# A change to a kernel

A Trainium2 kernel in raw Bass. Each change is traced through the code before it is run; then its result is given, and at the end why.

## The inputs

From the reference program:

~~~python
kernel_name = 'mk_prb_d2_jaxref_r8_2f1d19'
~~~

The reference program's inputs, by name, type and shape:

~~~text
L0_attn_x: float32 [8, 512, 128]
L0_attn_Wq: float32 [128, 128]
L0_attn_bq: float32 [128]
L0_attn_Wk: float32 [2, 128, 128]
L0_attn_bk: float32 [2, 128]
L0_attn_Wv: float32 [2, 128, 128]
L0_attn_bv: float32 [2, 128]
L0_attn_Wo: float32 [128, 128]
L0_attn_bo: float32 [128]
L0_attn_ln_g: float32 [128]
L0_attn_ln_b: float32 [128]
L0_ffn_router_w: float32 [8, 128]
L0_ffn_router_b: float32 [8]
L0_ffn_expert_w: float32 [8, 128, 128]
L0_ffn_expert_b: float32 [8, 128]
L1_attn_wq: float32 [128, 128]
L1_attn_wk: float32 [128, 128]
L1_attn_wv: float32 [128, 128]
L1_attn_wgq: float32 [128, 64]
L1_attn_wgk: float32 [128, 64]
L1_attn_wgv: float32 [128, 64]
L1_attn_r_out_w: float32 [64, 128]
L1_attn_gate_local_w: float32 [16, 8]
L1_attn_gate_remote_w: float32 [16, 8]
L1_attn_w_out: float32 [128, 128]
L1_ffn_gate_w: float32 [8, 128]
L1_ffn_w1: float32 [8, 128, 512]
L1_ffn_b1: float32 [8, 512]
L1_ffn_w2: float32 [8, 512, 128]
L1_ffn_b2: float32 [8, 128]
~~~

## The kernel

This version passes the check below. Parts that the changes do not touch are left out, as marked.

~~~python
from contextlib import ExitStack
import concourse.bass as bass
from concourse import mybir
F32 = mybir.dt.float32
BF16 = mybir.dt.bfloat16
I32 = mybir.dt.int32
ALU = mybir.AluOpType
ACT = mybir.ActivationFunctionType
AX = mybir.AxisListType.X
P = 128
EPS = 1e-5
NEG = -1e30
BAD_ROW = 1 << 20
class Chain:
    def __init__(self, eng, sem):
        self.eng, self.sem, self.n = eng, sem, 0
    def after(self, ins):
        ins.then_inc(self.sem, 1)
        self.n += 1
    def sync(self):
        self.eng.wait_ge(self.sem, self.n)
    def link(self, ins):
        self.after(ins)
        self.sync()
    def restart(self):
        self.sync()
        self.eng.sem_clear(self.sem)
        self.n = 0
def build(nc, d, out, sorted0, sorted1, ydram):
    B, S, C = d["L0_attn_x"].shape
    E = d["L0_ffn_router_w"].shape[0]
    F = d["L1_ffn_w1"].shape[2]
    NK = d["L0_attn_Wk"].shape[0]
    LAT = d["L1_attn_wgq"].shape[1]
    H, LH, HD, W, NL = 16, 8, 8, 32, 64
    T = S // P
# ... lines 37 to 41 left out
    NB = S // W
# ... lines 43 to 50 left out
    with ctx:
        def sb(name, shape, dt=F32):
            return ctx.enter_context(nc.sbuf_tensor(name, shape, dt))
        def sem(name):
            return ctx.enter_context(nc.semaphore(name))
# ... lines 56 to 66 left out
        ident = sb("ident", [P, P])
        onesb = sb("onesb", [P, 512], BF16)
        lower = sb("lower", [P, P], BF16)
        block1 = sb("block1", [P, H])
        bmask = sb("bmask", [P, H, HD])
# ... lines 72 to 79 left out
        wqT = sb("wqT", [C, C])
        wkT = sb("wkT", [C, NK * C])
        wvT = sb("wvT", [C, NK, C])
        wog = sb("wog", [C, C])
# ... lines 84 to 86 left out
        bv_bc = sb("bv_bc", [P, NK, C])
# ... lines 88 to 94 left out
        b3 = sb("b3", [3, 3 * C], BF16)
# ... lines 96 to 123 left out
        cmp_ = sb("cmp_", [P, NT1 * E])
# ... lines 125 to 130 left out
        mean = sb("mean", [P, NT])
        nq = sb("nq", [P, NT])
# ... lines 133 to 146 stand in the diff
        s_w = sem("s_w")
        s_w2 = sem("s_w2")
# ... lines 149 to 154 left out
        s_chain = sem("s_chain")
# ... lines 156 to 161 left out
        s_tp = sem("s_tp")
        s_xT = sem("s_xT")
        s_lg = sem("s_lg")
        s_cp = sem("s_cp")
        s_stat = sem("s_stat")
        s_root = sem("s_root")
        s_rt = sem("s_rt")
        s_rex = sem("s_rex")
        s_rps = sem("s_rps")
        s_slot = sem("s_slot")
# ... lines 172 to 180 stand in the diff
        start_views()
        raw = view(6 * C).rearrange("p (n c) -> p n c", n=6)
# ... lines 183 to 185 left out
        def load_list(eng, sem_, pairs):
            for dst, src in pairs:
                eng.dma_start(dst, src).then_inc(sem_, 16)
# ... lines 189 to 207 left out
        def late_loads(sp):
            def prefill(dst, sem_):
                v = dst.rearrange("(n p) c -> p n c", p=P)
                sp.dma_start(v, pre_row.unsqueeze(1).to_broadcast([P, dst.shape[0] // P, ROW])).then_inc(sem_, 16)
# ... lines 212 to 379 left out
        def norm_dve_rows(v, layer):
            with v.Fori(0, B // 2) as i:
                for r in range(2):
# ... lines 383 to 387 left out
                    for t in range(T):
                        xt = x_all[:, bass.ds(t0 + t, 1), :].rearrange("p a c -> p (a c)")
                        ins = v.tensor_scalar(xns[r][:, t, :], xt, mean[:, bass.ds(t0 + t, 1)],
# ... lines 391 to 407 left out
        s_lgu = sem("s_lgu")
        s_xT2 = sem("s_xT2")
# ... lines 410 to 439 left out
        def routing_dve(v, layer):
            ch = Chain(v, s_chain)
            nt = NT1 if layer else NT0
            for r in range(2):
                v.wait_ge(s_lgu, B * (layer + 1) + 2)
# ... lines 445 to 447 left out
            v.engine_nop().then_inc(s_rt, 1)
# ... lines 449 to 464 left out
            v.engine_nop().then_inc(s_rt, 1)
# ... lines 466 to 481 left out
                src, dst = dst, src
                step *= 2
# ... lines 484 to 489 stand in the diff
            ch.link(v.tensor_reduce(cnt[:, :], c3, AX, ALU.add))
            src2, dst2 = ends, endb
# ... lines 492 to 502 left out
            for c, m in ((0, m1), (1, m2))[:layer + 1]:
                ch.link(v.tensor_tensor(rc[:, :, :], rd[:, :, :], m[:, :, :], ALU.mult))
                ch.link(v.tensor_reduce(slotf[:, :], rc[:, :, :], AX, ALU.add))
                ch.link(v.tensor_copy(slot[:, c, :], slotf[:, :]))
            c4 = cmp_[:, 0:nt * E].rearrange("p (k e) -> p k e", e=E)
            ch.link(v.tensor_tensor(c4, kidx[:, 0:nt].unsqueeze(2).to_broadcast([P, nt, E]),
                                    src2[:, :].unsqueeze(1).to_broadcast([P, nt, E]), ALU.is_ge))
            ch.link(v.tensor_reduce(kexp[:, 0:nt], c4, AX, ALU.add))
            ch.link(v.tensor_scalar(expert[:, layer, 0:nt], kexp[:, 0:nt], float(E - 1), None, ALU.min))
# ... lines 512 to 521 stand in the diff
        def scatter_pool(g, layer, choice, dst):
            g.wait_ge(s_slot, layer + 1)
            g.wait_ge(s_cp, B * (layer + 1) + 2)
            g.wait_ge(s_pre[layer], 16)
            for t in range(NT):
# ... lines 527 to 740 stand in the diff
            with g.Fori(0, B) as b:
                xb = x_all[:, bass.ds(b * T, T), :]
                g.tensor_tensor(xb, xb, bo_bc[:, :].unsqueeze(1).to_broadcast([P, T, C]), ALU.add).then_inc(s_bo, 1)
        start_views()
        RING = 8
        f_x = [view(ROW) for _ in range(RING)]
        f_y = [view(C) for _ in range(RING)]
        f_xT = [view(P) for _ in range(2)]
        f_h = [view(F) for _ in range(2)]
# ... lines 750 to 756 stand in the diff
        def steps(eng, layer, lead, lag, step):
# ... lines 758 to 760 left out
            with eng.Fori(1, nt // RING - 1) as i:
# ... lines 762 to 771 left out
        def expert_of(eng, layer, k):
            return eng.value_load(expert[0:1, layer, bass.ds(k, 1)], min_val=0, max_val=E - 1)
        def ffn_sp(sp, layer, src):
            q = ffn_sems[layer]
            sv = src.rearrange("(n p) c -> p n c", p=P)
            def step(k, i, r):
                t = tile(layer, k, i, r, 0)
                if t:
# ... lines 780 to 788 stand in the diff
        def ffn_pe(pe, layer):
            q = ffn_sems[layer]
            def step(k, i, r):
                t = tile(layer, k, i, r, 1)
                if t:
                    n, u, rr = t
                    pe.wait_ge(q["ld"][rr], (u + 1) * 16)
                    pe.transpose(psum[:, rr % 2, 0:P], f_x[rr][:, 0:C], ident[:, :]).then_inc(q["xTp"], 1)
                t = tile(layer, k, i, r, 0)
                if t:
                    n, u, rr = t
                    e = expert_of(pe, layer, n)
                    pe.wait_ge(q["xT"], n + 1)
                    if layer:
                        pe.matmul(psum[:, 2 + rr % 2, :], f_xT[rr % 2],
                                  w1[:, bass.ds(e, 1), :].rearrange("p a f -> p (a f)"),
                                  start=True, stop=True).then_inc(q["hp"], 1)
                    else:
                        if not (isinstance(n, int) and n < 2):
                            pe.wait_ge(q["y"], n - 1)
                        pe.matmul(psum[:, 6 + rr % 2, 0:C], f_xT[rr % 2],
                                  weT[:, bass.ds(e, 1), :].rearrange("p a f -> p (a f)"),
                                  start=True, stop=True).then_inc(q["yp"], 1)
# ... lines 812 to 814 left out
                if t:
# ... lines 816 to 820 left out
                    mm.then_inc(q["hTp"], 1)
                t = tile(layer, k, i, r, -2)
                if t:
                    n, u, rr = t
                    e = expert_of(pe, layer, n)
                    pe.wait_ge(q["hT"], n + 1)
# ... lines 827 to 834 left out
        def ffn_act(act, layer):
            q = ffn_sems[layer]
            def step(k, i, r):
                t = tile(layer, k, i, r, 1)
                if t:
                    n, u, rr = t
                    act.wait_ge(q["xTp"], n + 1)
                    act.activation(f_xT[rr % 2], psum[:, rr % 2, 0:P], ACT.Copy).then_inc(q["xT"], 1)
                t = tile(layer, k, i, r, -1) if layer else None
                if t:
                    n, u, rr = t
                    act.wait_ge(q["hTp"], n + 1)
                    act.activation(f_hT[rr % 2], psum[:, 4 + rr % 2, :], ACT.Relu).then_inc(q["hT"], 1)
            steps(act, layer, 1, layer, step)
        def ffn_dve(v, layer):
            q = ffn_sems[layer]
            bias2 = b2_bc if layer else eb_bc
            def step(k, i, r):
                t = tile(layer, k, i, r, 0) if layer else None
                if t:
                    n, u, rr = t
                    e = expert_of(v, layer, n)
                    v.wait_ge(q["hp"], n + 1)
# ... lines 858 to 861 left out
                if t:
                    n, u, rr = t
                    e = expert_of(v, layer, n)
                    v.wait_ge(q["yp"], n + 1)
                    if not (isinstance(u, int) and u == 0):
                        v.wait_ge(q["sc"][rr], u * 16)
                    v.tensor_tensor(f_y[rr], psum[:, 6 + rr % 2, 0:C],
                                    bias2[:, bass.ds(e, 1), :].rearrange("p a f -> p (a f)"),
                                    ALU.add).then_inc(q["y"], 1)
            steps(v, layer, 0, 2 * layer, step)
        def ffn_pool(g, layer):
            q = ffn_sems[layer]
            def step(k, i, r):
                t = tile(layer, k, i, r, 0)
# ... lines 876 to 882 stand in the diff
            steps(g, layer, 0, 0, step)
        def ffn_scattered(eng, layer):
            for r in range(RING):
                eng.wait_ge(ffn_sems[layer]["sc"][r], 16 * ((NT1 if layer else NT0) // RING))
        def y0_loads(sp):
            ffn_scattered(sp, 0)
            for b in range(B):
# ... lines 890 to 894 left out
        XP = W + S
# ... lines 896 to 927 left out
        def use_counts(period, banks):
            seq = [(n, 0) for n in period if n in PROJ]
            for b in range(B):
                for n in period:
                    owner = b + (1 if n in PROJ else -1 if n in TAIL else 0)
                    if 0 <= owner < B:
                        seq.append((n, owner))
            seq += [(n, B - 1) for n in period if n in TAIL]
            seen, table = [0] * banks, {}
            for n, owner in seq:
                k = period.index(n) % banks
                seen[k] += 1
# ... lines 940 to 947 stand in the diff
        c_pfree = [sem(f"c_pfree{n}") for n in range(2)]
# ... lines 949 to 962 left out
        def attn1_init(g):
# ... lines 964 to 976 left out
            g.engine_nop().then_inc(c_init, 1)
        def attn1_loads(sp):
            sp.wait_ge(c_init, 1)
            for b in range(B):
                if b >= 2:
                    _, rdy, _, n = acc("gr", (b - 2, 0))
                    sp.wait_ge(rdy, n)
                    sp.wait_ge(c_xpr, b - 1)
                sp.dma_start(c_xT[b % 2][:, W:XP], xnT_all[:, b * S:(b + 1) * S]).then_inc(c_ld[b % 2], 16)
            for r in range(2):
                sp.wait_ge(c_ld[r], 16 * B // 2)
# ... lines 988 to 990 left out
        def attn1_pe(pe, prev, cur, nxt):
# ... lines 992 to 995 left out
            def project(name, bt):
# ... lines 997 to 999 left out
                xT = c_xT[r][:, W:XP]
# ... lines 1001 to 1022 left out
            def scores(u):
# ... lines 1024 to 1036 left out
                else:
                    t = u - 8
                    if t == 0:
                        pe.wait_ge(c_gqr, batch(cur) + 1)
                        pe.wait_ge(c_gkr, batch(cur) + 1)
# ... lines 1042 to 1046 left out
            def transposes(u, bt):
                if not bt:
                    return
                pe.wait_ge(c_pr, batch(bt) * U + (u + 1))
# ... lines 1051 to 1054 left out
            def values(u, bt):
                if not bt:
                    return
                pe.wait_ge(c_pTr, batch(bt) * U + (u + 1))
                if u in (0, 4, 8):
                    pe.wait_ge(c_vr[u // 4], batch(bt) + 1)
# ... lines 1061 to 1072 left out
            def local_out(hf):
                pe.wait_ge(c_zr, batch(cur) * 8 + (4 * hf + 4))
# ... lines 1075 to 1079 left out
            def tail(name):
                if not prev:
                    return
# ... lines 1083 to 1089 stand in the diff
                    pe.wait_ge(c_rTr, batch(prev) + 1)
                    o, rdy = begin(acc("remo", prev))
                    mm = pe.matmul(o, rout[:, :], c_rT, start=True, stop=True)
                else:
                    pe.wait_ge(c_cbr, batch(prev) + 1)
                    o, rdy = begin(acc("out", prev))
# ... lines 1096 to 1119 left out
        def attn1_act(act, prev, cur, nxt):
# ... lines 1121 to 1124 left out
            def queries(heads):
                o, free = bank(acc("Q", nxt))
                for h in heads:
                    ins = act.activation(c_q[:, :, h, :], o.rearrange("p (n q) -> p n q", n=NB), ACT.Copy,
                                         scale=head_m[:, h:h + 1])
                if G - 1 in heads:
                    ins.then_inc(free, 1)
            def keys(groups):
                o, free = bank(acc("K", nxt))
                for g in groups:
                    ins = act.activation(c_kz[:, g, W:XP], o, ACT.Copy, scale=row_m[:, g:g + 1])
# ... lines 1136 to 1145 left out
            def window_values(hf, bt):
                o, free = bank(acc(f"V{hf}", bt))
                ov = o.rearrange("p (j g e) -> p j g e", j=4, g=G)
                for bb in range(2):
                    row = slice(64 * bb, 64 * bb + 64)
                    ins = act.activation(c_v[row, 4 * hf:4 * hf + 4, :, bb, 0:W], ov[row, :, :, :], ACT.Copy)
# ... lines 1152 to 1159 left out
            def latent_values():
                o, free = bank(acc("GV", cur))
                ov = o[:, 0:LAT].rearrange("p (j b e) -> p j b e", j=LH // 2, b=2)
                for bb in range(2):
                    row = slice(64 * bb, 64 * bb + 64)
                    ins = act.activation(c_gv[row, :, bb, 0:HD], ov[row, :, bb, :], ACT.Copy)
# ... lines 1166 to 1211 left out
        def attn1_dve(v, prev, cur, nxt):
# ... lines 1213 to 1235 left out
            def onto_stream():
                o, free = bank(acc("out", prev))
                xb = x_all[:, bass.ds(batch(prev) * T, T), :]
                v.tensor_tensor(xb, xb, o.rearrange("p (t c) -> p t c", t=T), ALU.add).then_inc(free, 1)
            def normalise(u, bt):
# ... lines 1241 to 1246 left out
                if u < 8:
# ... lines 1248 to 1253 left out
                    v.wait_ge(c_zr, batch(bt) * 8 + (u + 1))
                    v.sem_inc(ofree, 1)
                else:
                    v.tensor_tensor(c_rem[:, u - 8, :].rearrange("p (h e) -> p h e", h=LH), ov[:, :, 0:HD],
                                    c_rs.unsqueeze(2).to_broadcast([P, LH, HD]), ALU.mult).then_inc(ofree, 1)
                    v.wait_ge(ofree, o_bank(u, bt)[3] + 1)
            def gated(hf, bt):
                if hf == 0:
                    v.wait_ge(c_tr_, batch(bt) + 1)
                o, free = bank(acc(f"loc{hf}", bt))
                h2 = slice(hf * S // 2, (hf + 1) * S // 2)
                v.scalar_tensor_tensor(out=c_lg[:, h2], in0=c_tl[:, h2], scalar=1.0,
                                       in1=o[:, 0:S // 2], op0=ALU.add, op1=ALU.mult).then_inc(free, 1)
# ... lines 1267 to 1269 left out
            for s in range(U):
                if cur:
# ... lines 1272 to 1274 left out
                    if s >= 2:
                        v.wait_ge(c_pr, batch(cur) * U + (s - 1))
                    v.tensor_tensor(c_sx[s % 2].rearrange("p (n j) -> p n j", n=8), sv,
                                    c_mx.unsqueeze(2).to_broadcast([P, 8, W2]), ALU.subtract).then_inc(c_sxr, 1)
                    v.wait_ge(c_sxr, batch(cur) * U + (s + 1))
                    v.sem_inc(free, 1)
# ... lines 1281 to 1289 left out
                normalise(*unit_at(s, 3, prev, cur))
                if s == 2 and prev:
                    v.sem_inc(c_remr, 1)
                if cur:
                    if s == 1:
# ... lines 1295 to 1300 stand in the diff
            stage(eng, None, (0, 0), (1, 0))
            with eng.Fori(0, B // 2 - 1) as i:
                stage(eng, (0, i), (1, i), (2, i))
                stage(eng, (1, i), (2, i), (3, i))
            stage(eng, (B - 2, 0), (B - 1, 0), None)
            stage(eng, (B - 1, 0), None, None)
# ... lines 1307 to 1324 left out
        def last_dve(v):
            ch = Chain(v, s_chain)
            with v.Fori(0, B // 2) as i:
                for r in range(2):
# ... lines 1329 to 1338 left out
                    v.sem_inc(z_x, 1)
                    ch.restart()
        def last_stores(act):
# ... lines 1342 to 1344 left out
            act.wait_ge(s_out, 16 * B)
        block = ctx.enter_context(nc.Block())
        @block.sync
        def _(sp):
# ... lines 1349 to 1351 left out
            for k in range(3):
                sp.dma_start(b3[k:k + 1, :], bparts[:, k, :]).then_inc(s_b3, 16)
# ... lines 1354 to 1359 stand in the diff
            sp.wait_ge(s_phase, 18)
            sp.wait_ge(s_sc, 16 * NT * 3)
            ffn_sp(sp, 1, sorted1)
            last_loads(sp)
        @block.gpsimd
        def _(g):
# ... lines 1366 to 1371 stand in the diff
            scatter_pool(g, 1, 0, sorted1)
            ids1(g)
# ... lines 1374 to 1376 left out
        def _(act):
            norm_act_root(act, 0)
            phase_end(act, 1)
# ... lines 1380 to 1386 stand in the diff
            norm_act_root(act, 1)
            norm_act(act, 1)
# ... lines 1389 to 1392 left out
            phase_end(act, 6)
            ffn_act(act, 1)
# ... lines 1395 to 1401 stand in the diff
            norm_dve_stats(v, 0)
            setup_dve(v)
            phase_end(v, 1)
            norm_dve_rows(v, 0)
            phase_end(v, 2)
# ... lines 1407 to 1417 stand in the diff
            routing_dve(v, 1)
            v.wait_ge(c_init, 1)
# ... lines 1420 to 1426 left out
        def _(pe):
            setup_pe(pe)
            phase_end(pe, 1)
            norm_pe(pe, 0)
            phase_end(pe, 2)
# ... lines 1432 to 1439 stand in the diff
            phase_end(pe, 5)
            routing_pe(pe, 1)
# ... lines 1442 to 1471 left out
~~~

## The check

Each version is built for the chip and then run in the instruction-level simulator with its race detector on. The run must end, and the outputs must be finite and agree with the reference within bounds. A version can fail by a data race, a semaphore race, a deadlock, NaN or inf, wrong values, a read of memory that it has not written, or a refusal by the build. The simulator fills memory that was never written with NaN and refuses most reads of bytes that still belong to an earlier tile. The race detector takes semaphore waits and drains, with what follows from them, as order. Queue order serves between TensorE's matmuls and transposes, except in the row-tile case below; on another engine it does not order a compute instruction's write after an earlier compute instruction's read, whatever the distance. It also counts as data races, when nothing orders them, two engines on one PSUM bank and 32-partition quadrant, reads included; two matmuls from different row tiles of one tiling mode into one bank and quadrant; and two Pool instructions in which different Q7 cores both read or both write the same 16 partitions, the cores being counted from each operand's start partition. A wait on an engine's compute instruction covers its earlier compute instructions. Most reads of SBUF or PSUM bytes last written under another tensor's name are refused, padding included.

## Change 1, to the kernel above

~~~diff
--- before.py
+++ after.py
@@ -133,14 +133,14 @@
         st4 = sb("st4", [P, T, 6])
         mv4 = sb("mv4", [P, T, 2])
         rstd = sb("rstd", [P, NT])
-        arena = sb("arena", [P, 20300])
+        arena = sb("arena", [P, 20620])
         at = [0]
         def start_views(n=0):
             at[0] = n
         def view(n, parts=P, dt=F32):
             a = arena[0:parts, at[0]:at[0] + n]
             at[0] += n
-            assert at[0] <= 20300, at[0]
+            assert at[0] <= 20620, at[0]
             return a if dt == F32 else a.bitcast(dt)
         psum = ctx.enter_context(nc.psum_tensor("psum", [P, 8, 512], F32))
         s_x = sem("s_x")
@@ -172,9 +172,9 @@
         s_sc = sem("s_sc")
         s_bo = sem("s_bo")
         s_out = sem("s_out")
-        s_alone = {e: sem(f"s_alone_{e}") for e in ("pe", "pool", "sp")}
-        def alone(eng, name):
-            eng.sem_inc(s_alone[name], 1)
+        s_alone = sem("s_alone")
+        def alone(eng):
+            eng.sem_inc(s_alone, 1)
         def phase_end(eng, n):
             eng.drain().then_inc(s_phase, 1)
             eng.wait_ge(s_phase, 3 * n)
@@ -484,6 +484,7 @@
             ch.link(v.tensor_copy(cnt[:, :], src[:, NT - 1, :]))
             ch.link(v.tensor_tensor(rd[:, :, :], src[:, :, :], tot, ALU.subtract))
             ch.link(v.tensor_tensor(rd[:, :, :], rd[:, :, :], before, ALU.add))
+            v.engine_nop().then_inc(s_rt, 1)
             c3 = cmp_[:, 0:E * NT].rearrange("p (e t) -> p e t", e=E)
             ch.link(v.tensor_tensor(c3, cnt[:, :].unsqueeze(2).to_broadcast([P, E, NT]),
                                     big_t[:, :].unsqueeze(1).to_broadcast([P, E, NT]), ALU.is_gt))
@@ -512,10 +513,10 @@
             ch.restart()
             v.engine_nop().then_inc(s_slot, 1)
         def routing_act(act, layer):
-            act.wait_ge(s_rt, 2 * layer + 1)
+            act.wait_ge(s_rt, 3 * layer + 1)
             act.activation(ex[:, :, :], ra[:, :, :], ACT.Exp).then_inc(s_rex, 1)
         def routing_pe(pe, layer):
-            pe.wait_ge(s_rt, 2 * layer + 2)
+            pe.wait_ge(s_rt, 3 * layer + 2)
             m = mb[:, :, :].rearrange("p t e -> p (t e)")
             pe.matmul(psum[:, 4, 0:NT * E], lower[:, :], m, start=True, stop=True)
             pe.matmul(psum[:, 5, 0:NT * E], onesb[:, 0:P], m, start=True, stop=True).then_inc(s_rps, 1)
@@ -527,214 +528,265 @@
                 g.indirect_dma_start(out=dst, out_offset=bass.IndirectOffsetOnAxis(ap=slot[:, choice, t:t + 1], axis=0),
                                      in_=xr_all[:, t, :], in_offset=None, bounds_check=dst.shape[0] - 1,
                                      oob_is_err=False).then_inc(s_sc, 16)
+        def batch(bt):
+            return bt[0] + bt[1] * 2
+        NKN = T * NK * H
+        NQN = T * H
+        NN = NKN + NQN
+        NG = C + 1
         start_views()
+        a_uk = view(B * 2 * S)
+        a_zqs = view(B * S)
+        a_nn = view(B * NN)
+        both = at[0]
         a_xT = [view(S) for _ in range(2)]
-        a_tq = view(S)
-        a_uq = view(S)
+        a_uq = [view(S) for _ in range(2)]
+        a_tk = [view(2 * S) for _ in range(2)]
+        a_sq = [view(S) for _ in range(2)]
+        a_k2 = view(2 * S)
+        start_views(both)
+        a_kh = [view(2 * S).rearrange("p (t k c) -> p t k c", t=T, k=NK) for _ in range(2)]
         a_zq = [view(S) for _ in range(2)]
-        a_sq = [view(S) for _ in range(2)]
-        a_tk = view(2 * S)
-        a_uk = view(2 * S)
-        a_k2 = view(2 * S)
-        a_kh = [view(2 * S).rearrange("p (t k c) -> p t k c", t=T, k=NK) for _ in range(2)]
-        NG = C + 1
-        a_G = view(2 * NG).rearrange("p (k c) -> p k c", k=NK)
+        a_G = [view(2 * NG).rearrange("p (k c) -> p k c", k=NK) for _ in range(2)]
         a_GT = view(2 * C).rearrange("p (k c) -> p k c", k=NK)
         a_s = view(2 * C).rearrange("p (k c) -> p k c", k=NK)
-        a_bd = [view(C) for _ in range(2)]
-        a_o = view(S).rearrange("p (t c) -> p t c", t=T)
+        a_bd = view(C)
         a_on = view(S).rearrange("p (t c) -> p t c", t=T)
         a_oT = view(S)
-        NKN = T * NK * H
-        NQN = T * H
-        NN = NKN + NQN + T
-        a_nn = view(NN)
-        a_nr = view(NN)
-        a_rq = [view(NQN) for _ in range(2)]
-        a_rl = view(T)
+        a_w = view(S)
+        a_o = [view(S).rearrange("p (t c) -> p t c", t=T) for _ in range(2)]
+        small = [cmp_[:, k:k + n] for k, n in ((0, NKN), (NKN, NQN), (NKN + NQN, NQN), (NKN + 2 * NQN, T),
+                                               (NKN + 2 * NQN + T, T), (NKN + 2 * NQN + 2 * T, T))]
+        a_kn, a_rq, a_ve, a_rl, a_nb = small[0], small[1:3], small[3], small[4], small[5]
         a_ld = [sem(f"a_ld{r}") for r in range(2)]
-        (a_q, a_tqr, a_qu, a_zqr, a_sqr, a_nsq, a_k, a_tkr, a_ku, a_ukr, a_k2r, a_nnr, a_nrr, a_khr, a_g, a_gs,
-         a_gt, a_gts, a_st, a_su, a_bdr, a_out, a_onr, a_oTp, a_oTs, a_wo, a_xu) = (
-            sem(n) for n in ("a_q a_tqr a_qu a_zqr a_sqr a_nsq a_k a_tkr a_ku a_ukr a_k2r a_nnr a_nrr a_khr a_g "
-                             "a_gs a_gt a_gts a_st a_su a_bdr a_out a_onr a_oTp a_oTs a_wo a_xu").split())
+        b_ld = [sem(f"b_ld{r}") for r in range(2)]
+        (a_q, a_tqr, a_uqr, a_zqr, a_sqr, a_nsq, a_nsu, a_k, a_tkr, a_ukr, a_k2r, a_red, a_root, b_all) = (
+            sem(n) for n in ("a_q a_tqr a_uqr a_zqr a_sqr a_nsq a_nsu a_k a_tkr a_ukr a_k2r a_red a_root "
+                             "b_all").split())
+        (b_kh, b_g, b_gs, b_gt, b_gts, b_st, b_bd, b_out, b_ve, b_sq, b_rl, b_on, b_oTp, b_oTs, b_wo, b_w, b_xu) = (
+            sem(n) for n in ("b_kh b_g b_gs b_gt b_gts b_st b_bd b_out b_ve b_sq b_rl b_on b_oTp b_oTs b_wo "
+                             "b_w b_xu").split())
         def attn0_loads(sp):
             sp.wait_ge(s_phase, 6)
             for b in range(B):
                 if b >= 2:
                     sp.wait_ge(a_k, b - 1)
                 sp.dma_start(a_xT[b % 2], xnT_all[:, b * S:(b + 1) * S]).then_inc(a_ld[b % 2], 16)
-        def attn0_pe(pe, cur, nxt):
+            sp.wait_ge(b_all, 1)
+            for b in range(B):
+                if b >= 2:
+                    sp.wait_ge(b_out, b - 1)
+                sp.dma_start(a_zq[b % 2], a_zqs[:, b * S:(b + 1) * S]).then_inc(b_ld[b % 2], 16)
+        def feat_pe(pe, prev, cur):
             if cur:
-                i, r = cur
-                b = i * 2 + r
-                pe.wait_ge(a_khr, b + 1)
+                b, r = batch(cur), cur[0] % 2
+                pe.wait_ge(a_ld[r], (cur[1] + (cur[0] // 2 + 1)) * 16)
+                pe.wait_ge(a_uqr, b + 1)
+                pe.matmul(psum[:, r, :], b3[:, 0:C], onesb[0:3, :], start=True, stop=False)
+                pe.matmul(psum[:, r, :], wqT[:, :], a_xT[r], start=False, stop=True).then_inc(a_q, 1)
+                pe.wait_ge(a_ukr, b + 1)
+                for t in range(T):
+                    o = psum[:, 2 + 2 * r + t // 2, (t % 2) * 2 * C:(t % 2 + 1) * 2 * C]
+                    pe.matmul(o, onesb[0:3, 0:P], b3[:, C:3 * C], start=True, stop=False)
+                    mm = pe.matmul(o, a_xT[r][:, t * P:(t + 1) * P], wkT[:, :], start=False, stop=True)
+                mm.then_inc(a_k, 1)
+            if prev:
+                b, r = batch(prev), prev[0] % 2
+                pe.wait_ge(a_sqr, b + 1)
+                pe.wait_ge(a_nsu, b + 1)
+                for t in range(T):
+                    mm = pe.matmul(psum[:, 6 + r, t * H:(t + 1) * H], a_sq[r][:, t * P:(t + 1) * P],
+                                   block1[:, :], start=True, stop=True)
+                mm.then_inc(a_nsq, 1)
+        def keys_psum(r):
+            return psum[:, 2 + 2 * r:4 + 2 * r, :].rearrange("p a c -> p (a c)")
+        def feat_act(act, prev, cur):
+            if cur:
+                b, r = batch(cur), cur[0] % 2
+                act.wait_ge(a_q, b + 1)
+                act.wait_ge(a_zqr, b + 1)
+                act.activation(a_uq[r], psum[:, r, :], ACT.Tanh, scale=0.5).then_inc(a_tqr, 1)
+                act.wait_ge(a_k, b + 1)
+                act.wait_ge(a_ukr, b + 1)
+                act.activation(a_tk[r], keys_psum(r), ACT.Tanh, scale=0.5).then_inc(a_tkr, 1)
+            if prev:
+                b = batch(prev)
+                act.wait_ge(a_ukr, b + 3)
+                act.wait_ge(a_red, b + 1)
+                act.activation(a_k2, a_uk[:, bass.ds(b * 2 * S, 2 * S)], ACT.Square, bias=1.0).then_inc(a_k2r, 1)
+            if cur:
+                b, r = batch(cur), cur[0] % 2
+                act.wait_ge(a_uqr, b + 3)
+                act.wait_ge(a_nsq, b)
+                act.activation(a_sq[r], a_uq[r], ACT.Square, bias=1.0).then_inc(a_sqr, 1)
+        def feat_dve(v, prev, cur):
+            if cur:
+                b, r = batch(cur), cur[0] % 2
+                v.wait_ge(a_tqr, b + 1)
+                v.scalar_tensor_tensor(out=a_uq[r], in0=a_uq[r], scalar=1.0, in1=psum[:, r, :], op0=ALU.add,
+                                       op1=ALU.mult).then_inc(a_uqr, 1)
+                v.wait_ge(a_uqr, b + 3)
+                v.tensor_scalar(a_zqs[:, bass.ds(b * S, S)], a_uq[r], 1.0, None, ALU.add).then_inc(a_zqr, 1)
+                v.wait_ge(a_tkr, b + 1)
+                v.scalar_tensor_tensor(out=a_uk[:, bass.ds(b * 2 * S, 2 * S)], in0=a_tk[r], scalar=1.0,
+                                       in1=keys_psum(r), op0=ALU.add, op1=ALU.mult).then_inc(a_ukr, 1)
+            if prev:
+                b, r = batch(prev), prev[0] % 2
+                v.wait_ge(a_k2r, b + 1)
+                v.tensor_reduce(a_nn[:, bass.ds(b * NN, NKN)], a_k2.rearrange("p (n e) -> p n e", e=HD), AX,
+                                ALU.add).then_inc(a_red, 1)
+                v.wait_ge(a_nsq, b + 2)
+                v.tensor_copy(a_nn[:, bass.ds(b * NN + NKN, NQN)], psum[:, 6 + r, 0:NQN]).then_inc(a_nsu, 1)
+        def features(eng, stage):
+            stage(eng, None, (0, 0))
+            with eng.Fori(0, B // 2 - 1) as i:
+                stage(eng, (0, i), (1, i))
+                stage(eng, (1, i), (2, i))
+            stage(eng, (B - 2, 0), (B - 1, 0))
+            stage(eng, (B - 1, 0), None)
+        def roots_act(act):
+            act.wait_ge(a_red, 1 + B)
+            act.wait_ge(a_nsu, 2 + B)
+            act.activation(a_nn, a_nn, ACT.Sqrt).then_inc(a_root, 1)
+        def roots_dve(v):
+            v.wait_ge(a_root, 1)
+            v.tensor_scalar(a_nn, a_nn, 2e-6, None, ALU.add).then_inc(a_root, 1)
+            v.wait_ge(a_root, 2)
+            v.wait_ge(a_zqr, 2 + B)
+            v.wait_ge(a_sqr, B)
+            v.sem_inc(b_all, 1)
+        def state_pe(pe, three, two, one):
+            if two:
+                b, r = batch(two), two[0] % 2
+                pe.wait_ge(b_gs, b + 1)
+                for k in range(NK):
+                    mm = pe.transpose(psum[:, 2 + r, k * C:(k + 1) * C], a_G[r][:, k, 0:C], ident[:, :])
+                mm.then_inc(b_gt, 1)
+                pe.wait_ge(b_gts, b + 1)
+                for k in range(NK):
+                    mm = pe.matmul(psum[:, 2 + r, 2 * C + k * C:2 * C + (k + 1) * C], a_GT[:, k, :], wvT[:, k, :],
+                                   start=True, stop=True)
+                mm.then_inc(b_st, 1)
+            if three:
+                b = batch(three)
+                pe.wait_ge(b_on, b + 1)
+                for t in range(T):
+                    mm = pe.transpose(psum[:, 6, t * P:(t + 1) * P], a_on[:, t, :], ident[:, :])
+                mm.then_inc(b_oTp, 1)
+                pe.wait_ge(b_oTs, b + 1)
+                pe.wait_ge(b_w, b + 1)
+                for t in range(T):
+                    mm = pe.matmul(psum[:, 7, t * C:(t + 1) * C], a_oT[:, t * P:(t + 1) * P], wog[:, :],
+                                   start=True, stop=True)
+                mm.then_inc(b_wo, 1)
+            if two:
+                b, r = batch(two), two[0] % 2
+                pe.wait_ge(b_bd, b + 1)
+                alone(pe)
+                pe.wait_ge(b_ld[r], (two[1] + (two[0] // 2 + 1)) * 16)
+                for t in range(T):
+                    mm = pe.matmul(psum[:, 4 + r, t * C:(t + 1) * C], a_zq[r][:, t * P:(t + 1) * P],
+                                   a_bd, start=True, stop=True)
+                mm.then_inc(b_out, 1)
+            if one:
+                b, r = batch(one), one[0] % 2
+                pe.wait_ge(b_kh, b + 1)
                 for k in range(NK):
                     for t in range(T):
-                        mm = pe.matmul(psum[:, 3, k * NG:(k + 1) * NG], a_kh[r][:, t, k, :],
+                        mm = pe.matmul(psum[:, r, k * NG:(k + 1) * NG], a_kh[r][:, t, k, :],
                                        xr_all[:, bass.ds(b * T + t, 1), 0:NG].rearrange("p a c -> p (a c)"),
                                        start=(t == 0), stop=(t == T - 1))
-                mm.then_inc(a_g, 1)
-            if nxt:
-                ni, nr = nxt
-                nb = ni * 2 + nr
-                pe.wait_ge(a_ld[nr], 16 * (ni + 1))
-                pe.wait_ge(a_qu, nb + 1)
-                pe.matmul(psum[:, 0, :], b3[:, 0:C], onesb[0:3, :], start=True, stop=False)
-                pe.matmul(psum[:, 0, :], wqT[:, :], a_xT[nr], start=False, stop=True).then_inc(a_q, 1)
-            if cur:
-                pe.wait_ge(a_gs, b + 1)
-                pe.wait_ge(a_su, b + 1)
+                mm.then_inc(b_g, 1)
+        def state_act(act, three, two, one):
+            if two:
+                b, r = batch(two), two[0] % 2
+                act.wait_ge(b_gt, b + 1)
+                act.activation(a_GT.rearrange("p k c -> p (k c)"), psum[:, 2 + r, 0:2 * C],
+                               ACT.Copy).then_inc(b_gts, 1)
+            if three:
+                b, r = batch(three), three[0] % 2
+                act.wait_ge(b_rl, b + 1)
+                for t in range(T):
+                    ins = act.activation(a_on[:, t, :], a_o[r][:, t, :], ACT.Identity, bias=a_nb[:, t:t + 1],
+                                         scale=a_rl[:, t:t + 1])
+                ins.then_inc(b_on, 1)
+                act.wait_ge(b_oTp, b + 1)
+                act.activation(a_oT, psum[:, 6, :], ACT.Copy).then_inc(b_oTs, 1)
+                act.wait_ge(b_wo, b + 1)
+                act.wait_ge(b_xu, b + 1)
+                act.activation(a_w, psum[:, 7, :], ACT.Copy).then_inc(b_w, 1)
+            if one:
+                b, r = batch(one), one[0] % 2
+                act.wait_ge(b_g, b + 1)
+                act.activation(a_G[r].rearrange("p k c -> p (k c)"), psum[:, r, 0:2 * NG],
+                               ACT.Copy).then_inc(b_gs, 1)
+            if two:
+                b = batch(two)
+                act.wait_ge(b_ve, b + 1)
+                act.activation(a_ve[:, :], a_ve[:, :], ACT.Sqrt).then_inc(b_sq, 1)
+        def state_dve(v, three, two, one):
+            ch = Chain(v, s_chain)
+            if three:
+                v.wait_ge(b_sq, batch(three) + 1)
+                ch.link(v.reciprocal(a_rl[:, :], a_ve[:, :]))
+                v.scalar_tensor_tensor(out=a_nb[:, :], in0=mv4[:, :, 0], scalar=-1.0, in1=a_rl[:, :], op0=ALU.mult,
+                                       op1=ALU.mult).then_inc(b_rl, 1)
+                v.wait_ge(b_rl, batch(three) + 1)
+            if one:
+                b, r = batch(one), one[0] % 2
+                ch.after(v.reciprocal(a_kn[:, :], a_nn[:, bass.ds(b * NN, NKN)]))
+                ch.after(v.reciprocal(a_rq[r][:, :], a_nn[:, bass.ds(b * NN + NKN, NQN)]))
+            if two:
+                b, r = batch(two), two[0] % 2
+                v.wait_ge(b_st, b + 1)
                 for k in range(NK):
-                    mm = pe.transpose(psum[:, 4, k * C:(k + 1) * C], a_G[:, k, 0:C], ident[:, :])
-                mm.then_inc(a_gt, 1)
-            if nxt:
-                pe.wait_ge(a_ku, nb + 1)
-                for t in range(T):
-                    o = psum[:, 1 + t // 2, (t % 2) * 2 * C:(t % 2 + 1) * 2 * C]
-                    pe.matmul(o, onesb[0:3, 0:P], b3[:, C:3 * C], start=True, stop=False)
-                    mm = pe.matmul(o, a_xT[nr][:, t * P:(t + 1) * P], wkT[:, :], start=False, stop=True)
-                mm.then_inc(a_k, 1)
-            if cur:
-                pe.wait_ge(a_gts, b + 1)
-                for k in range(NK):
-                    mm = pe.matmul(psum[:, 4, 2 * C + k * C:2 * C + (k + 1) * C], a_GT[:, k, :], wvT[:, k, :],
-                                   start=True, stop=True)
-                mm.then_inc(a_st, 1)
-            if nxt:
-                pe.wait_ge(a_sqr, nb + 1)
-                for t in range(T):
-                    mm = pe.matmul(psum[:, 6, t * H:(t + 1) * H], a_sq[nr][:, t * P:(t + 1) * P], block1[:, :],
-                                   start=True, stop=True)
-                mm.then_inc(a_nsq, 1)
-            if cur:
-                pe.wait_ge(a_bdr, b + 1)
-                pe.wait_ge(a_xu, b + 1)
-                for t in range(T):
-                    mm = pe.matmul(psum[:, 5, t * C:(t + 1) * C], a_zq[r][:, t * P:(t + 1) * P], a_bd[r],
-                                   start=True, stop=True)
-                mm.then_inc(a_out, 1)
-                pe.wait_ge(a_onr, b + 1)
-                for t in range(T):
-                    mm = pe.transpose(psum[:, 7, t * P:(t + 1) * P], a_on[:, t, :], ident[:, :])
-                mm.then_inc(a_oTp, 1)
-                pe.wait_ge(a_oTs, b + 1)
-                for t in range(T):
-                    mm = pe.matmul(psum[:, 5, t * C:(t + 1) * C], a_oT[:, t * P:(t + 1) * P], wog[:, :],
-                                   start=True, stop=True)
-                mm.then_inc(a_wo, 1)
-        def attn0_act(act, cur, nxt):
-            if cur:
-                i, r = cur
-                b = i * 2 + r
-                act.wait_ge(a_g, b + 1)
-                act.activation(a_G.rearrange("p k c -> p (k c)"), psum[:, 3, 0:2 * NG], ACT.Copy).then_inc(a_gs, 1)
-            if nxt:
-                ni, nr = nxt
-                nb = ni * 2 + nr
-                act.wait_ge(a_q, nb + 1)
-                act.wait_ge(a_qu, nb + 1)
-                act.activation(a_tq, psum[:, 0, :], ACT.Tanh, scale=0.5).then_inc(a_tqr, 1)
-            if cur:
-                act.wait_ge(a_gt, b + 1)
-                act.activation(a_GT.rearrange("p k c -> p (k c)"), psum[:, 4, 0:2 * C], ACT.Copy).then_inc(a_gts, 1)
-            if nxt:
-                act.wait_ge(a_k, nb + 1)
-                act.wait_ge(a_ku, nb + 1)
-                act.activation(a_tk, psum[:, 1:3, :].rearrange("p a c -> p (a c)"), ACT.Tanh,
-                               scale=0.5).then_inc(a_tkr, 1)
-                act.wait_ge(a_zqr, nb + 1)
-                act.activation(a_sq[nr], a_zq[nr], ACT.Square).then_inc(a_sqr, 1)
-                act.wait_ge(a_ukr, nb + 1)
-                act.activation(a_k2, a_uk, ACT.Square, bias=1.0).then_inc(a_k2r, 1)
-            lo = 0 if nxt else NKN + NQN
-            hi = NN if cur else NKN + NQN
-            act.wait_ge(a_nnr, nb + 1 if nxt else b + 2)
-            act.activation(a_nr[:, lo:hi], a_nn[:, lo:hi], ACT.Sqrt).then_inc(a_nrr, 1)
-            if cur:
-                act.wait_ge(a_oTp, b + 1)
-                act.activation(a_oT, psum[:, 7, :], ACT.Copy).then_inc(a_oTs, 1)
-        def attn0_dve(v, cur, nxt):
-            ch = Chain(v, s_chain)
-            if cur:
-                i, r = cur
-                b = i * 2 + r
-                v.wait_ge(a_st, b + 1)
-                for k in range(NK):
-                    ins = v.scalar_tensor_tensor(out=a_s[:, k, :], in0=bv_bc[:, k, :], scalar=a_G[:, k, C:C + 1],
-                                                 in1=psum[:, 4, 2 * C + k * C:2 * C + (k + 1) * C],
-                                                 op0=ALU.mult, op1=ALU.add)
-                    ch.after(ins)
+                    ch.after(v.scalar_tensor_tensor(out=a_s[:, k, :], in0=bv_bc[:, k, :],
+                                                    scalar=a_G[r][:, k, C:C + 1],
+                                                    in1=psum[:, 2 + r, 2 * C + k * C:2 * C + (k + 1) * C],
+                                                    op0=ALU.mult, op1=ALU.add))
                 ch.sync()
                 ch.link(v.tensor_tensor(a_s[:, 0, :], a_s[:, 0, :], a_s[:, 1, :], ALU.mult))
-                v.tensor_tensor(a_bd[r], a_s[:, 0, :], bmask[:, :, :].rearrange("p h e -> p (h e)"),
-                                ALU.mult).then_inc(a_bdr, 1)
-                v.engine_nop().then_inc(a_su, 1)
-            if nxt:
-                ni, nr = nxt
-                nb = ni * 2 + nr
-                v.wait_ge(a_tqr, nb + 1)
-                ch.link(v.scalar_tensor_tensor(out=a_uq, in0=a_tq, scalar=1.0, in1=psum[:, 0, :], op0=ALU.add,
-                                               op1=ALU.mult))
-                v.engine_nop().then_inc(a_qu, 1)
-                v.tensor_scalar(a_zq[nr], a_uq, 1.0, None, ALU.add).then_inc(a_zqr, 1)
-                v.wait_ge(a_tkr, nb + 1)
-                v.scalar_tensor_tensor(out=a_uk, in0=a_tk, scalar=1.0,
-                                       in1=psum[:, 1:3, :].rearrange("p a c -> p (a c)"), op0=ALU.add,
-                                       op1=ALU.mult).then_inc(a_ukr, 1)
-                v.wait_ge(a_ukr, nb + 1)
-                v.sem_inc(a_ku, 1)
-            if cur:
-                v.wait_ge(a_out, b + 1)
-                ch.link(v.tensor_tensor(a_o.rearrange("p t (h e) -> p (t h) e", e=HD),
-                                        psum[:, 5, :].rearrange("p (h e) -> p h e", e=HD),
-                                        a_rq[r].unsqueeze(2).to_broadcast([P, T * H, HD]), ALU.mult))
+                v.tensor_tensor(a_bd, a_s[:, 0, :], bmask[:, :, :].rearrange("p h e -> p (h e)"),
+                                ALU.mult).then_inc(b_bd, 1)
+                v.wait_ge(b_bd, b + 1)
+            alone(v)
+            ch.sync()
+            if one:
+                b, r = batch(one), one[0] % 2
+                v.scalar_tensor_tensor(out=a_kh[r].rearrange("p t k (h e) -> p (t k h) e", e=HD),
+                                       in0=a_uk[:, bass.ds(b * 2 * S, 2 * S)].rearrange("p (n e) -> p n e", e=HD),
+                                       scalar=1.0, in1=a_kn[:, :].unsqueeze(2).to_broadcast([P, NKN, HD]),
+                                       op0=ALU.add, op1=ALU.mult).then_inc(b_kh, 1)
+                v.wait_ge(b_kh, b + 1)
+            if two:
+                b, r = batch(two), two[0] % 2
+                v.wait_ge(b_out, b + 1)
+                ch.link(v.tensor_tensor(a_o[r].rearrange("p t (h e) -> p (t h) e", e=HD),
+                                        psum[:, 4 + r, :].rearrange("p (h e) -> p h e", e=HD),
+                                        a_rq[r][:, :].unsqueeze(2).to_broadcast([P, T * H, HD]), ALU.mult))
                 for t in range(T):
-                    ch.after(v.bn_stats(st4[:, t, :], a_o[:, t, :]))
+                    ch.after(v.bn_stats(st4[:, t, :], a_o[r][:, t, :]))
                 ch.sync()
                 for t in range(T):
                     ch.after(v.bn_aggr(mv4[:, t, :], st4[:, t, :]))
                 ch.sync()
-                ch.after(v.tensor_scalar(a_nn[:, NKN + NQN:NN], mv4[:, :, 1], EPS, None, ALU.add))
-            if nxt:
-                v.wait_ge(a_k2r, nb + 1)
-                ch.after(v.tensor_reduce(a_nn[:, 0:NKN], a_k2.rearrange("p (n e) -> p n e", e=HD), AX, ALU.add))
-                v.wait_ge(a_nsq, nb + 1)
-                ch.after(v.tensor_copy(a_nn[:, NKN:NKN + NQN], psum[:, 6, 0:NQN]))
-            ch.sync()
-            v.engine_nop().then_inc(a_nnr, 1)
-            v.wait_ge(a_nrr, nb + 1 if nxt else b + 2)
-            if nxt:
-                ch.link(v.tensor_scalar(a_nr[:, 0:NKN + NQN], a_nr[:, 0:NKN + NQN], 2e-6, None, ALU.add))
-                ch.after(v.reciprocal(a_nn[:, 0:NKN], a_nr[:, 0:NKN]))
-                ch.after(v.reciprocal(a_rq[nr], a_nr[:, NKN:NKN + NQN]))
-            if cur:
-                ch.link(v.reciprocal(a_rl, a_nr[:, NKN + NQN:NN]))
-                for t in range(T):
-                    ins = v.tensor_scalar(a_on[:, t, :], a_o[:, t, :], mv4[:, t, 0:1], a_rl[:, t:t + 1],
-                                          ALU.subtract, ALU.mult)
-                ins.then_inc(a_onr, 1)
-            ch.sync()
-            if nxt:
-                v.scalar_tensor_tensor(out=a_kh[nr].rearrange("p t k (h e) -> p (t k h) e", e=HD),
-                                       in0=a_uk.rearrange("p (n e) -> p n e", e=HD), scalar=1.0,
-                                       in1=a_nn[:, 0:NKN].unsqueeze(2).to_broadcast([P, NKN, HD]), op0=ALU.add,
-                                       op1=ALU.mult).then_inc(a_khr, 1)
-            if nxt:
-                v.wait_ge(a_khr, nb + 1)
-            if cur:
-                v.wait_ge(a_wo, b + 1)
+                v.tensor_scalar(a_ve[:, :], mv4[:, :, 1], EPS, None, ALU.add).then_inc(b_ve, 1)
+            alone(v)
+            ch.restart()
+        def state_pool(g):
+            with g.Fori(0, B) as b:
+                g.wait_ge(b_w, b + 2)
+                alone(g)
                 xb = x_all[:, bass.ds(b * T, T), :]
-                ch.link(v.tensor_tensor(xb, xb, psum[:, 5, :].rearrange("p (t c) -> p t c", t=T), ALU.add))
-                v.engine_nop().then_inc(a_xu, 1)
-            ch.restart()
-        def attn0(eng, stage):
-            stage(eng, None, (0, 0))
+                g.tensor_tensor(xb, xb, a_w.rearrange("p (t c) -> p t c", t=T), ALU.add).then_inc(b_xu, 1)
+        def states(eng, stage):
+            stage(eng, None, None, (0, 0))
+            stage(eng, None, (0, 0), (1, 0))
             with eng.Fori(0, B // 2 - 1) as i:
-                stage(eng, (i, 0), (i, 1))
-                stage(eng, (i, 1), (i + 1, 0))
-            last = B // 2 - 1
-            stage(eng, (last, 0), (last, 1))
-            stage(eng, (last, 1), None)
+                stage(eng, (0, i), (1, i), (2, i))
+                stage(eng, (1, i), (2, i), (3, i))
+            stage(eng, (B - 2, 0), (B - 1, 0), None)
+            stage(eng, (B - 1, 0), None, None)
         def bias_pool(g):
             g.wait_ge(s_bo, 1)
             g.wait_ge(s_phase, 6)
@@ -750,7 +802,7 @@
         f_hT = [view(F) for _ in range(2)]
         ffn_sems = []
         for layer in range(2):
-            q = {n: sem(f"f{layer}_{n}") for n in ("xTp", "xT", "hp", "h", "hTp", "hT", "yp", "y")}
+            q = {n: sem(f"f{layer}_{n}") for n in ("xTp", "xT", "yp", "y") + ("hp", "h", "hTp", "hT") * layer}
             q["ld"] = [sem(f"f{layer}_ld{r}") for r in range(RING)]
             q["sc"] = [sem(f"f{layer}_sc{r}") for r in range(RING)]
             ffn_sems.append(q)
@@ -780,9 +832,9 @@
                     k, n, r = t
                     if not (isinstance(n, int) and n == 0):
                         sp.wait_ge(q["sc"][r], n * 16)
-                        alone(sp, "sp")
+                        alone(sp)
                         sp.wait_ge(q["xTp"], k - (RING - 1))
-                        alone(sp, "sp")
+                        alone(sp)
                     sp.dma_start(f_x[r], sv[:, bass.ds(k, 1), :].rearrange("p a c -> p (a c)")).then_inc(
                         q["ld"][r], 16)
             steps(sp, layer, 0, 0, step)
@@ -876,7 +928,7 @@
                 if t:
                     n, u, rr = t
                     g.wait_ge(q["y"], n + 1)
-                    alone(g, "pool")
+                    alone(g)
                     g.indirect_dma_start(out=ydram, out_offset=bass.IndirectOffsetOnAxis(
                         ap=f_x[rr][:, C + 1:C + 2].bitcast(I32), axis=0), in_=f_y[rr], in_offset=None,
                         bounds_check=ydram.shape[0] - 1, oob_is_err=False).then_inc(q["sc"][rr], 16)
@@ -940,8 +992,6 @@
                 table[n, owner] = seen[k]
             return table
         acc_uses, pt_uses = use_counts(ACC, 4), use_counts(PT, 2)
-        def batch(bt):
-            return bt[0] + bt[1] * 2
         c_rdy = [sem(f"c_rdy{n}") for n in range(4)]
         c_free = [sem(f"c_free{n}") for n in range(4)]
         c_prdy = [sem(f"c_prdy{n}") for n in range(2)]
@@ -1083,7 +1133,7 @@
                 if name == "remT":
                     pe.wait_ge(c_remr, batch(prev) + 1)
                     o, rdy = begin(pt_bank("remT", prev))
-                    alone(pe, "pe")
+                    alone(pe)
                     for t in range(T):
                         mm = pe.transpose(o[0:LAT, t * P:(t + 1) * P], c_rem[:, t, :], ident[:, :])
                 elif name == "remo":
@@ -1295,6 +1345,7 @@
                         pooled()
                     if s == 3:
                         latent_keys()
+            alone(v)
             ch.restart()
         def attn1(eng, stage):
             stage(eng, None, None, (0, 0))
@@ -1354,6 +1405,7 @@
             attn0_loads(sp)
             sp.wait_ge(s_phase, 9)
             sp.wait_ge(s_sc, 16 * NT)
+            sp.wait_ge(b_xu, 1 + B)
             ffn_sp(sp, 0, sorted0)
             y0_loads(sp)
             attn1_loads(sp)
@@ -1366,6 +1418,7 @@
             setup_pool(g)
             bias_pool(g)
             scatter_pool(g, 0, 0, sorted0)
+            state_pool(g)
             g.wait_ge(s_sc, 16 * NT)
             ffn_pool(g, 0)
             attn1_init(g)
@@ -1380,7 +1433,9 @@
             norm_act(act, 0)
             phase_end(act, 2)
             routing_act(act, 0)
-            attn0(act, attn0_act)
+            features(act, feat_act)
+            roots_act(act)
+            states(act, state_act)
             phase_end(act, 3)
             ffn_act(act, 0)
             phase_end(act, 4)
@@ -1395,7 +1450,8 @@
             last_stores(act)
         @block.vector
         def _(v):
-            for s, n in [(s_lgu, 2), (s_tp, 2), (s_lg, 2), (s_xT2, 2), (s_cp, 2), (a_qu, 1), (a_ku, 1), (a_su, 1), (a_xu, 1)] + [
+            for s, n in [(s_lgu, 2), (s_tp, 2), (s_lg, 2), (s_xT2, 2), (s_cp, 2), (a_uqr, 2), (a_zqr, 2), (a_ukr, 2),
+                         (a_nsu, 2), (a_nsq, 1), (a_red, 1), (b_w, 1), (b_xu, 1)] + [
                     (q, 1) for q in c_free + c_pfree + c_ofree]:
                 v.sem_inc(s, n)
             v.wait_ge(s_x, 16 * B)
@@ -1407,11 +1463,14 @@
             routing_dve(v, 0)
             layer1_dve(v)
             v.wait_ge(s_bo, 1 + B)
-            attn0(v, attn0_dve)
+            features(v, feat_dve)
+            roots_dve(v)
+            states(v, state_dve)
             phase_end(v, 3)
             ffn_dve(v, 0)
             phase_end(v, 4)
             v.wait_ge(s_sc, 16 * NT)
+            v.wait_ge(b_xu, 1 + B)
             norm_dve_stats(v, 1)
             norm_dve_rows(v, 1)
             phase_end(v, 5)
@@ -1432,8 +1491,11 @@
             pe.wait_ge(s_const, 3)
             routing_pe(pe, 0)
             pe.wait_ge(s_b3, 48)
-            attn0(pe, attn0_pe)
+            pe.wait_ge(s_rt, 3)
+            features(pe, feat_pe)
+            states(pe, state_pe)
             phase_end(pe, 3)
+            pe.wait_ge(b_w, 1 + B)
             ffn_pe(pe, 0)
             phase_end(pe, 4)
             norm_pe(pe, 1)
~~~

### Trace

1. Hunks in order.
- `arena` grows from 20300 to 20620 floats.
- `s_alone` goes from three semaphores to one.
- `routing_dve` gains a third `s_rt` increment, and the waits on it become `3 * layer + 1` and `+ 2`.
- `attn0` splits into `features` (banks 0-7), `roots_*` and `states` (banks 0-7). It uses `a_uk`, `a_zqs`, `a_nn`, two overlaid view sets, and slices of `cmp_`.
- `state_pool` takes over the residual add.
- Layer 0 of the ffn loses `hp h hTp hT`.
- `batch` moves earlier, and `alone(v)` enters attn1.
- The engine programs gain waits on `b_xu`, `b_w` and `s_rt`, and the DVE's initial increments change.

2. Space. T=4 (S=512), C=128, NK=2 and H=16 give NKN=128, NQN=64, NN=192. With B=8 the prefix is 8·1024+8·512+8·192=13824. Set one adds 1024+1024+2048+1024+1024=6144, reaching 19968. Set two adds 2048+1024+516+256+256+128+512+512+512+1024=6788, reaching 20612 against the assert's 20620. That it fits so tightly supports B=8. SBUF grows 1280 bytes per partition; the full total cannot be formed. The `cmp_` slices need 128+64+64+4+4+4=268 columns of `NT1 * E`.

3. Semaphore count. Old: 2+27 for attn0 and 3 alone. New: 2+2+14+17=35 and 1, so +4. The ffn gives back 4, so the net is zero. Does layer 0 still use a removed key? The `hp` uses and the ACT's `hTp`/`hT` uses sit under `if layer`. `pe.wait_ge(q["hT"], n + 1)` shows no guard, and lines 812-814 are left out. In layer 0 the ACT never increments `hT`, so a PE reaching that wait would have hung the passing version. It is not reached.

4. `s_alone` is now incremented by SP, Pool, PE and DVE without order. No printed line waits on it or clears it, so there is no wait for those increments to race with.

5. `s_rt`. Layer 0 yields 1, 2, 3 and layer 1 yields 4, 5, 6. ACT waits 1 and 4, PE waits 2 and 5, and the new PE wait is 3. All increments are DVE's. The third follows two linked ops reading `tot` and `before`, so banks 4 and 5 have been read before PE writes them for batch 1. PE also writes banks 0-3 while DVE may be in `layer1_dve`, whose body is left out; the printed lines show no reader there.

6. Features, sync by numbers. `a_uqr`, `a_zqr`, `a_ukr` and `a_nsu` start at 2.
- PE waits `a_uqr >= b + 1`: free at b=0 and 1; b=2 needs 3, batch 0 consumed. DVE's op waited on `a_tqr`, so ACT's read of the bank is covered. `a_ukr` does the same for banks 2+2r and 3+2r.
- `a_tk[r]`: ACT waits `a_ukr` b+1, so batch b-2 was read.
- `a_uq[r]`: ACT's tanh overwrites it. DVE's old read is covered by `a_zqr` b+1. ACT's own earlier Square read is not ordered by ACT's queue. But PE waited `a_sqr` for b-2 in the stage before it issues `a_q` for b, and ACT waits that `a_q`. Ordered.
- `a_sq[r]`: ACT waits `a_nsq >= b` with a DVE start of 1, i.e. batch b-2 multiplied. PE's increments follow DVE's initial one through `a_sqr` and `a_uqr`, so the value 1 is not ambiguous.
- `a_k2` is single: ACT waits `a_red >= b + 1`, so all earlier batches are reduced. Bank 6+r: PE waits `a_nsu >= b + 1`, so batch b-2 is copied.

7. Can a stage block? In stage (b-1, b), PE's projections need SP's load and older DVE work. ACT does both tanhs, then Square of b-1, then `a_sq` of b. PE's norm matmul for b-1 needs the `a_sq` made one stage back. DVE's waits on `a_k2r` and `a_nsq` follow. No cycle, and the last stage drains alike.

8. The overlay. `b_all` follows `a_root` 2, `a_zqr` 2+B and `a_sqr` B. ACT's root waited all `a_red` and `a_nsu`. Thus `a_k2` has been reduced, `a_sq` read by PE (DVE waited every `a_nsq`), `a_tk` consumed (the k2 Square waited `a_ukr`), and `a_xT` read (`a_k`, then tanh, then DVE). Every set-two writer starts after this: SP through `b_all`, DVE directly, ACT through its roots. `a_nn` is rooted by ACT and then offset by DVE with a wait on 2.

9. States, stage (three=b-2, two=b-1, one=b).
- `a_kh[r]`: DVE waited `b_st` of b-1, later in PE order than `b_g` of b-2.
- `a_G[r]`: PE reads end before `b_g` of b; DVE's column read precedes `b_bd`, which PE awaited before that `b_g`.
- `a_bd` is single: DVE waited the previous `b_out` before rewriting it.
- Banks: r is copied (`b_gs`) before reuse. 2+r's ACT read is closed by `b_gts`, its DVE read by `b_bd`. 4+r's read passes `b_ve`, `b_sq`, `b_rl`, `b_on` before PE's next use two batches on. 6 is closed by `b_oTs`, 7 by `b_w`.
- `a_rl`/`a_nb`: DVE rewrites after `b_sq`, which ACT issues after the earlier normalising activations. `mv4` is read, then `v.wait_ge(b_rl, ...)`, then rewritten.
- `a_o[r]`: rewritten after `b_out`, behind PE's `b_on` wait.
- `a_kn` and `a_rq` are ordered by `ch.sync()` before use.

10. Loop trips and cycles there. The `b_ld` target is `(two[1] + (two[0] // 2 + 1)) * 16`: batches 0 and 1 give 16, 2 and 3 give 32, B-1=7 gives 64. SP waits `b_out >= b - 1` before reusing a slot. DVE makes `b_kh` before waiting `b_out`; PE needs `b_on`, which needs `b_gt`, made earlier in PE's own stage, and `b_rl`, issued at the stage's start. No circle. `ch.restart()` syncs before its clear, on DVE only.

11. Pool. `b_w` starts at 1, so `b + 2` means ACT wrote `a_w` for b. ACT waits `b_xu >= b + 1`, so b-1 was added. Pool now reads SBUF `a_w`, not PSUM, which it cannot touch. This add follows the bias add through DVE's `s_bo` wait. The later readers `norm_dve_stats(v, 1)` and SP's ffn both wait `b_xu` 1+B.

12. Values: Square with bias 1.0 equals the old square of `a_zq`; Identity with `-mean*rl` and `rl` equals subtract-then-multiply; the 2e-6 stays on the norms only and EPS on the variance. DVE's fused ops take one PSUM tensor each.

13. Weighing. No fault was found in the printed lines. The riskiest new access is ACT's rewrite of `a_uq[r]` behind its own Square, closed by PE's `a_sqr` wait ahead of `a_q`. What remains is unseen: whether `layer1_dve` or late setup still uses high arena bytes or bank 3 when features begin, and the SBUF total. The forecast is a pass; a data race there would be the next most likely result.

Verdict before the run: it passes the check (chance of passing: 78 in 100).

### Result

The version passed the check.

## Why change 1 passed

A near version was refused by the build:

~~~text
ValueError: I-780 (InstTensorTensor): ins[1], tensor 'psum', is in PSUM, which the Pool engine (nc.gpsimd) cannot read or write, and the compiler refuses it. Issue this instruction on nc.vector or nc.scalar, or give it a tensor in SBUF
  line 1525, in kernel: build(nc, d, out, sorted0, sorted1, ydram)
  line 1412, in build: @block.gpsimd
  line 1417, in _: state_pool(g)
  line 778, in state_pool: g.tensor_tensor(xb, xb, psum[:, 7, :].rearrange("p (t c) -> p t c", t=T), ALU.add).then_inc(b_xu, 1)
~~~

From that version to this one (the hunks that bear on the fault; 6 others are left out):

~~~diff
--- before.py
+++ after.py
@@ -553,10 +554,9 @@
         a_on = view(S).rearrange("p (t c) -> p t c", t=T)
         a_oT = view(S)
+        a_w = view(S)
         a_o = [view(S).rearrange("p (t c) -> p t c", t=T) for _ in range(2)]
-        a_kn = sb("a_kn", [P, NKN])
-        a_rq = [sb(f"a_rq{r}", [P, NQN]) for r in range(2)]
-        a_ve = sb("a_ve", [P, T])
-        a_rl = sb("a_rl", [P, T])
-        a_nb = sb("a_nb", [P, T])
+        small = [cmp_[:, k:k + n] for k, n in ((0, NKN), (NKN, NQN), (NKN + NQN, NQN), (NKN + 2 * NQN, T),
+                                               (NKN + 2 * NQN + T, T), (NKN + 2 * NQN + 2 * T, T))]
+        a_kn, a_rq, a_ve, a_rl, a_nb = small[0], small[1:3], small[3], small[4], small[5]
         a_ld = [sem(f"a_ld{r}") for r in range(2)]
         b_ld = [sem(f"b_ld{r}") for r in range(2)]
@@ -564,7 +564,7 @@
             sem(n) for n in ("a_q a_tqr a_uqr a_zqr a_sqr a_nsq a_nsu a_k a_tkr a_ukr a_k2r a_red a_root "
                              "b_all").split())
-        (b_kh, b_g, b_gs, b_gt, b_gts, b_st, b_bd, b_out, b_ve, b_sq, b_rl, b_on, b_oTp, b_oTs, b_wo, b_xu) = (
+        (b_kh, b_g, b_gs, b_gt, b_gts, b_st, b_bd, b_out, b_ve, b_sq, b_rl, b_on, b_oTp, b_oTs, b_wo, b_w, b_xu) = (
             sem(n) for n in ("b_kh b_g b_gs b_gt b_gts b_st b_bd b_out b_ve b_sq b_rl b_on b_oTp b_oTs b_wo "
-                             "b_xu").split())
+                             "b_w b_xu").split())
         def attn0_loads(sp):
             sp.wait_ge(s_phase, 6)
@@ -675,5 +675,5 @@
                 mm.then_inc(b_oTp, 1)
                 pe.wait_ge(b_oTs, b + 1)
-                pe.wait_ge(b_xu, b + 1)
+                pe.wait_ge(b_w, b + 1)
                 for t in range(T):
                     mm = pe.matmul(psum[:, 7, t * C:(t + 1) * C], a_oT[:, t * P:(t + 1) * P], wog[:, :],
@@ -713,4 +713,7 @@
                 act.wait_ge(b_oTp, b + 1)
                 act.activation(a_oT, psum[:, 6, :], ACT.Copy).then_inc(b_oTs, 1)
+                act.wait_ge(b_wo, b + 1)
+                act.wait_ge(b_xu, b + 1)
+                act.activation(a_w, psum[:, 7, :], ACT.Copy).then_inc(b_w, 1)
             if one:
                 b, r = batch(one), one[0] % 2
@@ -773,8 +776,8 @@
         def state_pool(g):
             with g.Fori(0, B) as b:
-                g.wait_ge(b_wo, b + 1)
+                g.wait_ge(b_w, b + 2)
                 alone(g)
                 xb = x_all[:, bass.ds(b * T, T), :]
-                g.tensor_tensor(xb, xb, psum[:, 7, :].rearrange("p (t c) -> p t c", t=T), ALU.add).then_inc(b_xu, 1)
+                g.tensor_tensor(xb, xb, a_w.rearrange("p (t c) -> p t c", t=T), ALU.add).then_inc(b_xu, 1)
         def states(eng, stage):
             stage(eng, None, None, (0, 0))
@@ -1448,5 +1452,5 @@
         def _(v):
             for s, n in [(s_lgu, 2), (s_tp, 2), (s_lg, 2), (s_xT2, 2), (s_cp, 2), (a_uqr, 2), (a_zqr, 2), (a_ukr, 2),
-                         (a_nsu, 2), (a_nsq, 1), (a_red, 1), (b_xu, 1)] + [
+                         (a_nsu, 2), (a_nsq, 1), (a_red, 1), (b_w, 1), (b_xu, 1)] + [
                     (q, 1) for q in c_free + c_pfree + c_ofree]:
                 v.sem_inc(s, n)
~~~

The add into `x_all` now runs on Pool. A Trainium skill page says GpSimd can neither read nor write PSUM, and the build message repeats it. The near version gave Pool `psum[:, 7, :]` as the second input of `state_pool`'s `tensor_tensor`. The build refused I-780, naming `ins[1]` and tensor `psum`.

The passing version has ACT, which may read PSUM, run `act.activation(a_w, psum[:, 7, :], ACT.Copy).then_inc(b_w, 1)`, and Pool adds `a_w`, an SBUF view. The two-step handoff needs its own order:
- ACT waits `b_wo` at b + 1, so the matmuls for b are done, and `b_xu` at b + 1. That semaphore starts at 1, so the add of b - 1 has finished with the single `a_w`.
- Pool waits `b_w` at b + 2; with the start of 1, the copy of b has landed.
- PE waits `b_w` at b + 1 before it rewrites bank 7, so the copy of b - 1 has been read out.

In the kernel before the change the same add read `psum[:, 5, :]` on DVE, which may read PSUM; that engine protected it. The refusal gave no program, so whether the near version had any other fault is not run.

On a chip. No chip run of this version is shown, and a pass in the simulator leaves that open.

The trace in hindsight. The forecast was right. Step 11 decided it: Pool reads `a_w`, "not PSUM, which it cannot touch".

False steps:
- Step 11, "The later readers `norm_dve_stats(v, 1)` and SP's ffn": `ffn_sp` loads sorted rows into `f_x`, arena views; it does not read `x_all`.
- Step 12, "DVE's fused ops take one PSUM tensor each": those writing `a_uq`, `a_uk` and `a_s` do; those writing `a_kh` and `a_nb` take none.

Step 3 on `hT` and step 5 on `tot` and `before` rested on left-out lines. Step 2 took the fit, 20612 against 20620, as support for B=8. The pass settles, for the checker, the doubts about `layer1_dve`, late setup and total space.

To carry over. When an elementwise op moves to Pool, check each operand's memory. If one is in PSUM, either the op stays on the vector or scalar engine, or another engine copies it to SBUF first, and the copy needs a wait for its producer, for its reader and for reuse of the bank.
